# A change to a kernel

A Trainium2 kernel in Tile. Each change is traced through the code before it is run; then its result is given, and at the end why.

## The inputs

The reference program's inputs, by name, type and shape:

~~~text
x: float32 [16, 512, 512]
ctx_768: float32 [16, 120, 384]
g_xattn: float32 [1]
g_ffn: float32 [1]
L0_xattn_Wq: float32 [512, 512]
L0_xattn_bq: float32 [512]
L0_xattn_Wk: float32 [384, 512]
L0_xattn_bk: float32 [512]
L0_xattn_Wv: float32 [384, 512]
L0_xattn_bv: float32 [512]
L0_xattn_Wo: float32 [512, 512]
L0_xattn_bo: float32 [512]
L0_ffn_weight_q: int8 [512, 512]
L0_ffn_weight_scale: float32 [512]
L0_ffn_bias: float32 [512]
~~~

## The kernel

This version passes the check below.

~~~python
from contextlib import ExitStack
import concourse.bass as bass
import concourse.tile as tile
from concourse import mybir, bass_isa
from concourse.masks import make_identity
from concourse._compat import with_exitstack
FP = mybir.dt.float32
HP = mybir.dt.float16
I8 = mybir.dt.int8
I32 = mybir.dt.int32
AF = mybir.ActivationFunctionType
ALU = mybir.AluOpType
AX = mybir.AxisListType
PSUM = bass.MemoryType.PSUM
B, S, D, DC, KV = 16, 512, 512, 384, 120
NS = S // 128
NJ = 4
NG = 4
CQ = D // 128
CK = DC // 128
MAGIC = 12582912.0
MSH = 2.0 ** -15
EXPMASK = 0x7F800000
@with_exitstack
def flamingo(ctx, tc, x, y, g_x, g_f, Wq, bq, Wk, bk, Wv, bv, Wo, bo, w8, wsc, fb, out):
    nc = tc.nc
    act, dve, pool, pe, sp = nc.scalar, nc.vector, nc.gpsimd, nc.tensor, nc.sync
    cp = ctx.enter_context(tc.tile_pool(name="const", bufs=1))
    xp = ctx.enter_context(tc.tile_pool(name="xp", bufs=4))
    fp = ctx.enter_context(tc.tile_pool(name="fp", bufs=2))
    ffp = ctx.enter_context(tc.tile_pool(name="ffp", bufs=4))
    hp = ctx.enter_context(tc.tile_pool(name="hp", bufs=1))
    qsp = ctx.enter_context(tc.tile_pool(name="qsp", bufs=6))
    pp = ctx.enter_context(tc.tile_pool(name="pp", bufs=4))
    op = ctx.enter_context(tc.tile_pool(name="op", bufs=4))
    sm = ctx.enter_context(tc.tile_pool(name="sm", bufs=3))
    ps_s = ctx.enter_context(tc.tile_pool(name="ps_s", bufs=1, space=PSUM))
    ps_o = ctx.enter_context(tc.tile_pool(name="ps_o", bufs=1, space=PSUM))
    ps_g = ctx.enter_context(tc.tile_pool(name="ps_g", bufs=4, space=PSUM))
    x_v = x.rearrange("b (p s) d -> b p s d", s=NS)
    o_v = out.rearrange("b (p s) d -> b p s d", s=NS)
    xt = {}
    def load_x(b):
        xt[b] = xp.tile([128, NS, D], FP, tag="x", name=f"x{b}")
        sp.dma_start(out=xt[b], in_=x_v[b])
    load_x(0)
    wf_q = [pp.tile([128, 2, D], FP, tag="P", name=f"wfq{i}") for i in range(2)]
    for i in range(2):
        act.dma_start(out=wf_q[i], in_=Wq[256 * i : 256 * i + 256, :].rearrange("(c p) n -> p c n", p=128))
    bias3 = cp.tile([128, 3, NJ], FP)
    for i, v in enumerate((bq, bk, bv)):
        act.dma_start(out=bias3[:, i, :], in_=v.rearrange("(j p) -> p j", p=128))
    gates = cp.tile([128, 2], FP)
    act.dma_start(out=gates[:, 0:1], in_=g_x.partition_broadcast(128))
    act.dma_start(out=gates[:, 1:2], in_=g_f.partition_broadcast(128))
    tg = cp.tile([128, 2], FP)
    act.activation(tg, gates, AF.Tanh)
    eps = cp.tile([128, 1], FP)
    pool.memset(eps, 1e-5)
    magic = cp.tile([128, 1], FP)
    pool.memset(magic, MAGIC)
    ident = cp.tile([128, 128], HP)
    make_identity(nc, ident)
    sel = cp.tile([KV, NG, 32], FP)
    pool.memset(sel, 0.0)
    for g in range(NG):
        pool.memset(sel[:, g].rearrange("p (a b) -> p a b", b=NG)[:, :, g : g + 1], 1.0)
    ks = [cp.tile([97, NG, NJ, KV], HP, name=f"ks{i}") for i in range(2)]
    kd = [cp.tile([128, NJ, NG, KV], HP, name=f"kd{i}") for i in range(2)]
    yhl = cp.tile([128, 2, DC], HP)
    for i in range(2):
        pool.memset(ks[i][96:97], -(2.0 ** 15))
        pool.memset(kd[i], 0.0)
    pool.memset(yhl, 0.0)
    stat = cp.tile([128, 8], FP)
    sall = cp.tile([128, 8], FP)
    part = cp.tile([128, 8], FP)
    def amax(dst, src, ax):
        dve.tensor_reduce(dst, src, ax, ALU.max, apply_absolute_value=True)
    for i in range(2):
        amax(part[:, i : i + 1], wf_q[i], AX.XY)
    dve.tensor_tensor(stat[:, 0:1], part[:, 0:1], part[:, 1:2], ALU.max)
    amax(stat[:, 1:2], bias3[:, 0, :], AX.X)
    pool.partition_all_reduce(sall[:, 0:2], stat[:, 0:2], 128, bass_isa.ReduceOp.max)
    def pow2(dst, src):
        dve.tensor_scalar(dst, src, 1e-12, None, ALU.max)
        dve.tensor_single_scalar(dst.bitcast(I32), dst.bitcast(I32), EXPMASK, ALU.bitwise_and)
    tq = cp.tile([128, 1], FP)
    dve.scalar_tensor_tensor(tq, sall[:, 1:2], 1.0 / 512, sall[:, 0:1], ALU.mult, ALU.add)
    p_q = cp.tile([128, 1], FP)
    pow2(p_q, tq)
    s_q = cp.tile([128, 1], FP)
    dve.reciprocal(s_q, p_q)
    dve.tensor_scalar(s_q, s_q, 8.0, None, ALU.mult)
    bq4 = cp.tile([128, NJ], FP)
    dve.tensor_scalar(bq4, bias3[:, 0, :], s_q, 4.0, ALU.mult, ALU.mult)
    w_q = cp.tile([128, 2, CQ, D], HP)
    w_k = cp.tile([128, 2, CK, D], HP)
    w_v = cp.tile([128, 2, CK, D], HP)
    w_o = cp.tile([128, 2, CQ, D], HP)
    def split(wt, c0, n, src, s):
        act.activation(wt[:, 0, c0 : c0 + n, :], src, AF.Copy, scale=s)
        dve.scalar_tensor_tensor(
            wt[:, 1, c0 : c0 + n, :], src, s, wt[:, 0, c0 : c0 + n, :], ALU.mult, ALU.subtract
        )
    for i in range(2):
        split(w_q, 2 * i, 2, wf_q[i], s_q)
    y_f = y.rearrange("b k d -> (b k d)").rearrange("(p f) -> p f", p=128)
    NYF = B * KV * DC // 128
    yp = cp.tile([128, 6], FP)
    for i in range(6):
        yt = qsp.tile([128, NYF // 6], FP, tag="qs", name=f"ys{i}")
        sp.dma_start(out=yt, in_=y_f[:, i * (NYF // 6) : (i + 1) * (NYF // 6)])
        amax(yp[:, i : i + 1], yt, AX.X)
    amax(stat[:, 7:8], yp, AX.X)
    def load_k(w, nm):
        ts = [pp.tile([128, 2, D], FP, tag="P", name=f"wf{nm}{i}") for i in range(2)]
        act.dma_start(out=ts[0], in_=w[0:256, :].rearrange("(c p) n -> p c n", p=128))
        act.dma_start(out=ts[1][:, 0:1, :], in_=w[256:384, :].rearrange("(c p) n -> p c n", p=128))
        return ts
    wf_k = load_k(Wk, "k")
    wf_v = load_k(Wv, "v")
    for i, ts in ((2, wf_k), (4, wf_v)):
        amax(part[:, i : i + 1], ts[0], AX.XY)
        amax(part[:, i + 1 : i + 2], ts[1][:, 0, :], AX.X)
        dve.tensor_tensor(stat[:, i : i + 1], part[:, i : i + 1], part[:, i + 1 : i + 2], ALU.max)
    amax(stat[:, 3:4], bias3[:, 1, :], AX.X)
    amax(stat[:, 5:6], bias3[:, 2, :], AX.X)
    wf_o = [hp.tile([128, 2, D], FP, tag=t, name=f"wfo{i}") for i, t in enumerate(("oh", "ol"))]
    for j in range(NJ):
        for i in range(2):
            act.dma_start(
                out=wf_o[i][32 * j : 32 * j + 32],
                in_=Wo[128 * j + 64 * i : 128 * j + 64 * i + 64, :].rearrange("(g d) n -> d g n", d=32),
            )
    for i in range(2):
        amax(part[:, i : i + 1], wf_o[i], AX.XY)
    dve.tensor_tensor(stat[:, 6:7], part[:, 0:1], part[:, 1:2], ALU.max)
    pool.partition_all_reduce(sall[:, 2:8], stat[:, 2:8], 128, bass_isa.ReduceOp.max)
    pv = cp.tile([128, 6], FP)
    dve.tensor_scalar(pv[:, 0:1], sall[:, 2:3], 1e-12, None, ALU.max)
    dve.tensor_scalar(pv[:, 1:2], sall[:, 4:5], 1e-12, None, ALU.max)
    dve.tensor_scalar(pv[:, 2:4], sall[:, 6:8], 1e-12, None, ALU.max)
    ay = cp.tile([128, 1], FP)
    dve.tensor_scalar(ay, sall[:, 7:8], float(DC), None, ALU.mult)
    dve.scalar_tensor_tensor(pv[:, 4:5], sall[:, 2:3], ay, sall[:, 3:4], ALU.mult, ALU.add)
    dve.scalar_tensor_tensor(pv[:, 5:6], sall[:, 4:5], ay, sall[:, 5:6], ALU.mult, ALU.add)
    pow2(pv, pv)
    iv = cp.tile([128, 6], FP)
    dve.reciprocal(iv, pv)
    s8 = cp.tile([128, 4], FP)
    dve.tensor_scalar(s8, iv[:, 0:4], 8.0, None, ALU.mult)
    s_y = s8[:, 3:4]
    py64 = cp.tile([128, 1], FP)
    dve.tensor_scalar(py64, pv[:, 3:4], 1.0 / 64, None, ALU.mult)
    s_k = cp.tile([128, 1], FP)
    dve.tensor_scalar(s_k, iv[:, 4:5], 2.0 ** 9, None, ALU.mult)
    c_k = cp.tile([128, 1], FP)
    dve.scalar_tensor_tensor(c_k, pv[:, 0:1], py64, s_k, ALU.mult, ALU.mult)
    c_v = cp.tile([128, 1], FP)
    dve.tensor_tensor(c_v, pv[:, 1:2], py64, ALU.mult)
    bks = cp.tile([128, NJ], FP)
    dve.tensor_scalar(bks, bias3[:, 1, :], s_k, None, ALU.mult)
    s_o = cp.tile([128, 1], FP)
    dve.tensor_scalar(s_o, iv[:, 5:6], 2.0 ** 13, None, ALU.mult)
    c_o = cp.tile([128, 1], FP)
    dve.scalar_tensor_tensor(c_o, pv[:, 5:6], 2.0 ** -16, pv[:, 2:3], ALU.mult, ALU.mult)
    dve.tensor_tensor(c_o, c_o, tg[:, 0:1], ALU.mult)
    e_s = cp.tile([128, 1], FP)
    dve.scalar_tensor_tensor(e_s, pv[:, 4:5], (32.0 ** -0.5) / (32.0 * 512.0), p_q, ALU.mult, ALU.mult)
    split(w_k, 0, 2, wf_k[0], s8[:, 0:1])
    split(w_k, 2, 1, wf_k[1][:, 0:1, :], s8[:, 0:1])
    split(w_v, 0, 2, wf_v[0], s8[:, 1:2])
    split(w_v, 2, 1, wf_v[1][:, 0:1, :], s8[:, 1:2])
    for i in range(2):
        split(w_o, 2 * i, 2, wf_o[i], s8[:, 2:3])
    bvb = cp.tile([KV, D], FP)
    act.dma_start(out=bvb, in_=bv.partition_broadcast(KV))
    bob = cp.tile([128, D], FP)
    act.dma_start(out=bob, in_=bo.partition_broadcast(128))
    wsg = cp.tile([128, D], FP)
    act.dma_start(out=wsg, in_=wsc.partition_broadcast(128))
    fbb = cp.tile([128, D], FP)
    act.dma_start(out=fbb, in_=fb.partition_broadcast(128))
    dve.tensor_scalar(bob, bob, tg[:, 0:1], None, ALU.mult)
    dve.tensor_scalar(wsg, wsg, tg[:, 1:2], None, ALU.mult)
    dve.tensor_scalar(fbb, fbb, tg[:, 1:2], None, ALU.mult)
    w8t = pp.tile([128, CQ * D // 4], I32, tag="P", name="w8t")
    act.dma_start(out=w8t.rearrange("p (c n) -> p c n", c=CQ), in_=w8.rearrange("(c p) n -> p c n", p=128))
    w8h = pp.tile([128, CQ * D], HP, tag="P", name="w8h")
    pool.tensor_copy(w8h, w8t.bitcast(I8))
    w_f = cp.tile([128, CQ * CQ, 128], HP)
    sp.dma_start_transpose(w_f, w8h)
    w_fv = w_f.rearrange("p (o i) n -> p i o n", i=CQ)
    def rstd_of(mv, tagp):
        ve = sm.tile([128, NS], FP, tag=tagp + "ve")
        pool.tensor_scalar(ve, mv[:, :, 1], 1e-5, None, ALU.add)
        lg = sm.tile([128, NS], FP, tag=tagp + "lg")
        act.activation(lg, mv[:, :, 1], AF.Ln, bias=eps)
        r0 = sm.tile([128, NS], FP, tag=tagp + "r0")
        act.activation(r0, lg, AF.Exp, scale=-0.5)
        t = sm.tile([128, NS], FP, tag=tagp + "t")
        pool.tensor_tensor(t, r0, r0, ALU.mult)
        pool.tensor_tensor(t, t, ve, ALU.mult)
        pool.tensor_scalar(t, t, -0.5, 1.5, ALU.mult, ALU.add)
        return r0, t
    xT = {}
    def stage_A(b):
        st = sm.tile([128, NS, 6], FP, tag="st1", name="st1")
        mv = sm.tile([128, NS, 2], FP, tag="mv1", name="mv1")
        r4 = sm.tile([128, NS], FP, tag="r4", name="r4")
        box = {}
        items = []
        def stats(s):
            def f():
                dve.bn_stats(st[:, s, :], xt[b][:, s, :])
                dve.bn_aggr(mv[:, s, :], st[:, s, :])
            return f
        def scal():
            for k in ("xh", "xl"):
                box[k] = hp.tile([128, NS, D], HP, tag=k, name=k)
            r0, t = rstd_of(mv, "a")
            dve.scalar_tensor_tensor(r4, r0, 4.0, t, ALU.mult, ALU.mult)
        def norm(s):
            def f():
                xf = ffp.tile([128, D], FP, tag="f", name="xf")
                dve.tensor_scalar(
                    xf, xt[b][:, s, :], mv[:, s, 0:1], r4[:, s : s + 1], ALU.subtract, ALU.mult
                )
                xh, xl = box["xh"], box["xl"]
                act.activation(xh[:, s, :], xf, AF.Copy)
                pool.tensor_tensor(xl[:, s, :], xf, xh[:, s, :], ALU.subtract)
                pool.tensor_tensor(xt[b][:, s, :], xt[b][:, s, :], bob, ALU.add)
            return f
        def tr():
            t = [hp.tile([128, NS * CQ, 128], HP, tag=f"xT{i}", name=f"xT{i}") for i in range(2)]
            sp.dma_start_transpose(t[0], box["xh"].rearrange("p s d -> p (s d)"))
            sp.dma_start_transpose(t[1], box["xl"].rearrange("p s d -> p (s d)"))
            xT[b] = [v.rearrange("d (s c) p -> d c s p", c=CQ) for v in t]
        for s in range(NS):
            items.append((b - 1.55 + 0.05 * s, stats(s)))
        items.append((b - 1.36, scal))
        for s in range(NS):
            items.append((b - 1.34 + 0.08 * s, norm(s)))
        items.append((b - 1.0, tr))
        return items
    V = {}
    kst = {}
    def stage_K(b):
        i = b % 2
        def ld():
            yt = hp.tile([KV, DC], FP, tag="y", name="yt")
            sp.dma_start(out=yt, in_=y[b])
            kst["y", b] = yt
        def sp_():
            yt = kst["y", b]
            act.activation(yhl[0:KV, 0, :], yt, AF.Copy, scale=s_y[0:KV])
            dve.scalar_tensor_tensor(
                yhl[0:KV, 1, :], yt, s_y[0:KV], yhl[0:KV, 0, :], ALU.mult, ALU.subtract
            )
            yT = hp.tile([128, 2, CK, 128], HP, tag="yT", name="yT")
            sp.dma_start_transpose(
                yT.rearrange("d h c p -> d (h c) p"), yhl.rearrange("p h d -> p (h d)")
            )
            kst["yT", b] = yT
        def kproj():
            yT = kst["yT", b]
            pk = ps_g.tile([128, NJ, KV], FP, tag="g", name="pk")
            for j in range(NJ):
                n = 0
                for c in range(CK):
                    for (wi, yi) in ((0, 0), (0, 1), (1, 0)):
                        pe.matmul(
                            pk[:, j, :], w_k[:, wi, c, 128 * j : 128 * j + 128], yT[:, yi, c, 0:KV],
                            start=n == 0, stop=n == 3 * CK - 1,
                        )
                        n += 1
            kf = hp.tile([128, NJ, KV], FP, tag="kf", name="kf")
            dve.scalar_tensor_tensor(
                kf, pk, c_k, bks.unsqueeze(2).to_broadcast([128, NJ, KV]), ALU.mult, ALU.add
            )
            kh = hp.tile([128, NJ, KV], HP, tag="kh", name="kh")
            act.activation(kh, kf, AF.Copy)
            kl = hp.tile([128, NJ, KV], HP, tag="kl", name="kl")
            pool.tensor_tensor(kl, kf, kh, ALU.subtract)
            for g in range(NG):
                r = slice(32 * g, 32 * g + 32)
                sp.dma_start(out=kd[i][r, :, g, :], in_=kh[r])
                sp.dma_start(out=ks[i][0:32, g], in_=kh[r])
                sp.dma_start(out=ks[i][32:64, g], in_=kh[r])
                sp.dma_start(out=ks[i][64:96, g], in_=kl[r])
        def vproj():
            yT = kst["yT", b]
            pvv = ps_g.tile([KV, D], FP, tag="g", name="pvv")
            n = 0
            for c in range(CK):
                for (yi, wi) in ((0, 0), (0, 1), (1, 0)):
                    pe.matmul(
                        pvv, yT[:, yi, c, 0:KV], w_v[:, wi, c, :], start=n == 0, stop=n == 3 * CK - 1
                    )
                    n += 1
            V[b] = fp.tile([KV, D], FP, tag="V", name="V")
            dve.scalar_tensor_tensor(V[b], pvv, c_v[0:KV], bvb, ALU.mult, ALU.add)
        return [(b - 2.0, ld), (b - 1.5, sp_), (b - 1.05, kproj), (b - 0.3, vproj)]
    QS = {}
    qhl = {}
    def stage_Q(b):
        items = []
        qh = fp.tile([128, NJ, S], HP, tag="qh", name="qh")
        ql = hp.tile([128, NJ, S], HP, tag="xl", name="ql")
        qhl[b] = qh
        def proj(j):
            def f():
                pq = ps_g.tile([128, S], FP, tag="g", name="pq")
                n = 0
                for c in range(CQ):
                    for (wi, xi) in ((0, 0), (0, 1), (1, 0)):
                        pe.matmul(
                            pq.rearrange("p (s t) -> p s t", t=128),
                            w_q[:, wi, c, 128 * j : 128 * j + 128], xT[b][xi][:, c],
                            start=n == 0, stop=n == 3 * CQ - 1,
                        )
                        n += 1
                act.activation(qh[:, j, :], pq, AF.Identity, bias=bq4[:, j : j + 1])
                dve.scalar_tensor_tensor(
                    ql[:, j, :], pq, bq4[:, j : j + 1], qh[:, j, :], ALU.add, ALU.subtract
                )
            return f
        def stack():
            for g in range(NG):
                t = qsp.tile([97, NJ, S], HP, tag="qs", name=f"qs{b}_{g}")
                QS[b, g] = t
                r = slice(32 * g, 32 * g + 32)
                sp.dma_start(out=t[0:32], in_=qh[r])
                sp.dma_start(out=t[32:64], in_=ql[r])
                sp.dma_start(out=t[64:96], in_=qh[r])
        for j in range(NJ):
            items.append((b - 0.9 + 0.14 * j, proj(j)))
        items.append((b - 0.45, stack))
        return items
    def stage_C(b):
        i = b % 2
        items = []
        M = sm.tile([128, NS, NG, NJ], FP, tag="M", name="M")
        def mx(j, s):
            def f():
                pm = ps_g.tile([128, NG, KV], FP, tag="g", name="pm")
                pe.matmul(
                    pm, qhl[b][:, j, 128 * s : 128 * s + 128], kd[i][:, j], start=True, stop=True
                )
                dve.tensor_reduce(M[:, s, :, j], pm, AX.X, ALU.max)
            return f
        def row():
            Mh = sm.tile([128, NS, NG * NJ], HP, tag="Mh", name="Mh")
            dve.tensor_scalar(Mh, M.rearrange("p s g j -> p s (g j)"), MSH, None, ALU.mult)
            pmt = ps_g.tile([16, S], FP, tag="g", name="pmt")
            for s in range(NS):
                pe.matmul(pmt[:, 128 * s : 128 * s + 128], Mh[:, s, :], ident, start=True, stop=True)
            mT = hp.tile([16, S], HP, tag="mT", name="mT")
            act.activation(mT, pmt, AF.Copy)
            for g in range(NG):
                sp.dma_start(out=QS[b, g][96:97], in_=mT[4 * g : 4 * g + 4, :])
        for j in range(NJ):
            for s in range(NS):
                items.append((b - 0.7 + 0.14 * j + 0.03 * s, mx(j, s)))
        items.append((b - 0.1, row))
        return items
    den = {}
    Ou = {}
    OT = {}
    def stage_D(b):
        i = b % 2
        items = []
        P = {}
        def sc(g, h):
            def f():
                pss = ps_s.tile([KV, 2, S], FP, tag="s", name="pss")
                for k in range(2):
                    j = 2 * h + k
                    pe.matmul(pss[:, k, :], ks[i][:, g, j, :], QS[b, g][:, j, :], start=True, stop=True)
                P[g, h] = pp.tile([KV, 2, S], FP, tag="P", name="P")
                act.activation(P[g, h], pss, AF.Exp, scale=e_s[0:KV])
            return f
        def av(g):
            def f():
                if g == 0:
                    den[b] = ps_o.tile([128, S], FP, tag="den", name="den")
                po = ps_o.tile([128, S], FP, tag="o", name="po")
                for j in range(NJ):
                    r = slice(32 * j, 32 * j + 32)
                    pe.matmul(po[r], V[b][:, 128 * j + 32 * g : 128 * j + 32 * g + 32],
                              P[g, j // 2][:, j % 2, :], start=True, stop=True,
                              tile_position=(0, 32 * j))
                for j in range(NJ):
                    r = slice(32 * j, 32 * j + 32)
                    pe.matmul(den[b][r], sel[:, g, :], P[g, j // 2][:, j % 2, :],
                              start=g == 0, stop=g == NG - 1, tile_position=(0, 32 * j))
                Ou[b, g] = op.tile([128, S], FP, tag="ou", name="ou")
                act.activation(Ou[b, g], po, AF.Copy, scale=s_o)
            return f
        def rec():
            rc = hp.tile([128, S], FP, tag="rc", name="rc")
            dve.reciprocal(rc, den[b])
            Ou[b, "rc"] = rc
            OT[b] = [hp.tile([128, NG, S], HP, tag=t, name=t) for t in ("oh", "ol")]
        def fin(g):
            def f():
                R = ffp.tile([128, D], FP, tag="f", name="R")
                dve.stream_shuffle(R, Ou[b, "rc"], [g] * 32)
                o = Ou[b, g]
                pool.tensor_tensor(o, o, R, ALU.mult)
                act.activation(OT[b][0][:, g, :], o, AF.Copy)
                pool.tensor_tensor(OT[b][1][:, g, :], o, OT[b][0][:, g, :], ALU.subtract)
            return f
        for g in range(NG):
            for h in range(2):
                items.append((b + 0.24 * g + 0.12 * h, sc(g, h)))
            items.append((b + 0.24 * g + 0.25, av(g)))
        items.append((b + 1.0, rec))
        for g in range(NG):
            items.append((b + 1.02 + 0.04 * g, fin(g)))
        return items
    def stage_W(b):
        items = []
        st = sm.tile([128, NS, 6], FP, tag="st2", name="st2")
        mv = sm.tile([128, NS, 2], FP, tag="mv2", name="mv2")
        am = sm.tile([128, NS], FP, tag="am", name="am")
        nm = sm.tile([128, NS], FP, tag="nm", name="nm")
        xs = sm.tile([128, NS], FP, tag="xs", name="xs")
        qs = sm.tile([128, NS], FP, tag="qsc", name="qsc")
        xc = hp.tile([128, NS, D], FP, tag="xc", name="xc")
        box = {}
        def wo(s):
            def f():
                pw = ps_g.tile([128, D], FP, tag="g", name="pw")
                n = 0
                for g in range(NG):
                    for (oi, wi) in ((0, 0), (0, 1), (1, 0)):
                        pe.matmul(pw, OT[b][oi][:, g, 128 * s : 128 * s + 128], w_o[:, wi, g, :],
                                  start=n == 0, stop=n == 3 * NG - 1)
                        n += 1
                x1 = xt[b][:, s, :]
                dve.scalar_tensor_tensor(x1, pw, c_o, x1, ALU.mult, ALU.add)
                dve.bn_stats(st[:, s, :], x1)
                dve.bn_aggr(mv[:, s, :], st[:, s, :])
                pool.tensor_scalar(nm[:, s : s + 1], mv[:, s, 0:1], -1.0, None, ALU.mult)
                act.activation(xc[:, s, :], x1, AF.Identity, bias=nm[:, s : s + 1])
                amax(am[:, s : s + 1], xc[:, s, :], AX.X)
                pool.tensor_tensor(x1, x1, fbb, ALU.add)
            return f
        def scal():
            box["q"] = hp.tile([128, NS, D], HP, tag="xT0", name="xq")
            r0, t = rstd_of(mv, "w")
            r = sm.tile([128, NS], FP, tag="r2", name="r2")
            pool.tensor_tensor(r, r0, t, ALU.mult)
            a = sm.tile([128, NS], FP, tag="a2", name="a2")
            pool.tensor_tensor(a, am, r, ALU.mult)
            dve.tensor_scalar(a, a, 1e-6, None, ALU.max)
            pool.tensor_scalar(xs, a, 1.0 / 127.0, None, ALU.mult)
            ra = sm.tile([128, NS], FP, tag="ra", name="ra")
            dve.reciprocal(ra, a)
            dve.scalar_tensor_tensor(qs, ra, 127.0, r, ALU.mult, ALU.mult)
        def quant(s):
            def f():
                act.activation(xc[:, s, :], xc[:, s, :], AF.Identity, bias=magic, scale=qs[:, s : s + 1])
                dve.tensor_scalar(box["q"][:, s, :], xc[:, s, :], MAGIC, None, ALU.subtract)
            return f
        def tr():
            box["T"] = hp.tile([128, NS * CQ, 128], HP, tag="xqT", name="xqT")
            sp.dma_start_transpose(box["T"], box["q"].rearrange("p s d -> p (s d)"))
        def ffn(s):
            def f():
                pf = ps_g.tile([128, D], FP, tag="g", name="pf")
                for c in range(CQ):
                    pe.matmul(pf.rearrange("p (o n) -> p o n", n=128), box["T"][:, s * CQ + c, :],
                              w_fv[:, c], start=c == 0, stop=c == CQ - 1)
                t = ffp.tile([128, D], FP, tag="f", name="t")
                dve.scalar_tensor_tensor(t, pf, xs[:, s : s + 1], wsg, ALU.mult, ALU.mult)
                pool.tensor_tensor(xt[b][:, s, :], xt[b][:, s, :], t, ALU.add)
            return f
        def store():
            sp.dma_start(out=o_v[b], in_=xt[b])
        for s in range(NS):
            items.append((b + 1.22 + 0.1 * s, wo(s)))
        items.append((b + 1.61, scal))
        for s in range(NS):
            items.append((b + 1.63 + 0.05 * s, quant(s)))
        items.append((b + 1.85, tr))
        for s in range(NS):
            items.append((b + 1.98 + 0.08 * s, ffn(s)))
        items.append((b + 2.3, store))
        return items
    todo = []
    for b in range(B):
        if b:
            todo.append((b - 2.2, lambda b=b: load_x(b)))
        todo += [(b - 1.56, "A", b), (b - 2.01, "K", b), (b - 0.91, "Q", b), (b - 0.71, "C", b),
                 (b - 0.001, "D", b), (b + 1.21, "W", b)]
    import heapq
    stages = {"A": stage_A, "K": stage_K, "Q": stage_Q, "C": stage_C, "D": stage_D, "W": stage_W}
    h = []
    n = 0
    for it in todo:
        h.append((round(it[0], 5), n, it[1:]))
        n += 1
    heapq.heapify(h)
    while h:
        _, _, it = heapq.heappop(h)
        if callable(it[0]):
            it[0]()
        else:
            for k, f in stages[it[0]](it[1]):
                heapq.heappush(h, (round(k, 5), n, (f,)))
                n += 1
_INS = [
    "x", "ctx_768", "g_xattn", "g_ffn", "L0_xattn_Wq", "L0_xattn_bq", "L0_xattn_Wk", "L0_xattn_bk",
    "L0_xattn_Wv", "L0_xattn_bv", "L0_xattn_Wo", "L0_xattn_bo", "L0_ffn_weight_q",
    "L0_ffn_weight_scale", "L0_ffn_bias",
]
def build(nc, args):
    with tile.TileContext(nc, schedule_with_timeline_sim=True) as tc:
        flamingo(tc, *args)
def kernel(**inputs):
    import numpy as _np
    import concourse.bacc as _bacc
    from concourse.bass_utils import run_bass_kernel_spmd as _run
    nc = _bacc.Bacc("TRN2", target_bir_lowering=False, num_devices=1)
    arrays, args = {}, []
    for name in _INS:
        a = _np.ascontiguousarray(inputs[name])
        if a.dtype.itemsize == 1:
            a = a.view(_np.int32)
        arrays[f"in_{name}_dram"] = a
        args.append(
            nc.dram_tensor(f"in_{name}_dram", a.shape, mybir.dt.from_np(a.dtype), kind="ExternalInput").ap()
        )
    args.append(nc.dram_tensor("out_0_dram", (B, S, D), FP, kind="ExternalOutput").ap())
    build(nc, args)
    r = _run(nc, [arrays], core_ids=[0])
    return r.results[0]["out_0_dram"]
~~~

## The check

Each version is built for the chip and then run in the instruction-level simulator with its race detector on. The run must end, and the outputs must be finite and agree with the reference within bounds. A version can fail by a data race, a semaphore race, a deadlock, NaN or inf, wrong values, a read of memory that it has not written, or a refusal by the build. The simulator fills memory that was never written with NaN and refuses most reads of bytes that still belong to an earlier tile. Tile gives a tile its slot at its first write; tiles of one tag take their slots in the order in which the code first writes them, while other ready work may be reordered; a deadlock over slots is found when the kernel is built.

## Change 1, to the kernel above

~~~diff
--- before.py
+++ after.py
@@ -518,7 +518,7 @@
     "L0_ffn_weight_scale", "L0_ffn_bias",
 ]
 def build(nc, args):
-    with tile.TileContext(nc, schedule_with_timeline_sim=True) as tc:
+    with tile.TileContext(nc) as tc, tc.manual_schedule():
         flamingo(tc, *args)
 def kernel(**inputs):
     import numpy as _np
~~~

### Trace

1. The diff has one hunk, in `build`. `tile.TileContext(nc, schedule_with_timeline_sim=True)` becomes `tile.TileContext(nc)` with `tc.manual_schedule()` entered beside it. No tile, shape, index, operand, tag or buffer count moves. What moves is who decides the order of instructions. The body of `manual_schedule` is not printed; its name says that the order written in the code stands, per engine. Every slot wait must then be met by work that the written order allows to run.

2. Written order: the set-up, then heap pops by rounded key. `load_x(0)` is in the set-up and `load_x(b)` is at b-2.2. The stage items carry their own keys. Each tag is tested by asking whether a tile's first write comes before the last use of the tile whose slot it takes.

3. Tag "P", `bufs=4`: wfq0, wfq1, wfk0, wfk1 fill it. wfv0 and wfv1 displace wfq, whose last read, `split(w_q, ...)`, is written earlier. w8t and w8h displace wfk after `split(w_k, ...)`. In stage D, `sc` writes two tiles per g at b+0.24g and b+0.24g+0.12, and `av` reads them at b+0.24g+0.25. At most four tiles are live even when `sc(g+1,0)` comes at +0.24. This closes.

4. Tag "qs", `bufs=6`: stack(1) at 0.55 takes two free slots and then those of QS[0,0] and QS[0,1], whose last reads are at 0.12 and 0.36. In the middle, stack(8) at 7.55 displaces QS[6,2], QS[6,3], QS[7,0], QS[7,1], last read at 7.36 or earlier. stack(15) at 14.55 has the same spacing. This closes.

5. Further tags. "xl": `xl` is read by `tr` at b-1.0, `ql` is written from b-0.9 and read at b-0.45, and the next `xl` is written at b-0.34. "xT0": for W of b, proj(b+2) ends at b+1.52, `quant` writes from b+1.63, `tr` reads at b+1.85, and A's `tr` of b+3 writes at b+2.0. "oh"/"ol": `fin` starts at b+1.02 and `wo` ends at b+1.52. "den": read at b+1.0, next written at b+1.25. "ou": last used at b+1.14, next written at b+1.25. "V": two slots, last read at b+0.97, displaced at b+1.7. All close.

6. Tag "yT", one slot: `(b - 1.5, sp_)` writes it and `(b - 0.3, vproj)` is its last reader. The transpose for b=1 is at -0.5, while vproj(0) is at -0.3. So SP must wait for work written later. Is that a cycle? vproj(0) is on PE, and PE's work between them (proj(3) at -0.48, mx of j=2 and 3) needs xT(0), qh and kd, whose SP transfers were all issued earlier. The `stack` at -0.45 is delayed behind the waiting transpose but feeds none of that. With separate engine queues the wait is met. A builder that allots slots strictly in one global order would already stop here; that is not shown.

7. Tag "x", `bufs=4`: x0 to x3 are loaded in the set-up and at -1.2, -0.2 and 0.8. x4 is loaded by `sp.dma_start(out=xt[b], in_=x_v[b])` at 4-2.2 = 1.8 and needs x0's slot. Who last uses x0? `pool.tensor_tensor(xt[b][:, s, :], xt[b][:, s, :], t, ALU.add)` in `ffn` at 1.98 to 2.22, and `sp.dma_start(out=o_v[b], in_=xt[b])` at 2.3.

8. Can x0 be released while SP stands at x4's load? The store that releases it is on SP too, at 2.3, behind the load. Even `ffn(0)` needs `box["T"]`, made by `sp.dma_start_transpose(box["T"], ...)` on SP at 1.85, again behind. By the Trainium skill's overview, each engine has its own instruction stream and program counter, and the DMA page says a semaphore wait for a DMA happens on the issuing sequencer before dispatch. So SP holds at the load, and neither transpose nor store is issued. The cycle is load x4 → release of x0 → store 0 → SP past load x4.

9. Could the old version avoid it? With reordering, the load of x4 waits for its slot while the other ready SP work, transpose and store included, goes ahead. The change takes exactly that away. No second failure class turns up: arithmetic, operands and space are unchanged.

10. Ranking: the x4 cycle is certain in any schedule that keeps SP's written order; the yT inversion could be met earlier only by a stricter builder, and with the same kind of failure. The forecast is a deadlock over slots, most likely found at build.

Verdict before the run: it deadlocks (chance of passing: 4 in 100).

### Result

The version deadlocked.

~~~text
DeadlockException: Deadlock detected!
Tile x4_1387 (needed by I-1388, InstDMACopy from kernel.py::45) is waiting for a slot of tag 'x' of pool 'xp' (bufs=4); all of that tag's slots are held by x0_93, x1_309, x2_560, x3_896.
If the tiles on a line above must be live at the same time, raise bufs= for their tag or give some of them another tag.
  line 538, in kernel: build(nc, args)
  line 521, in build: with tile.TileContext(nc) as tc, tc.manual_schedule():
~~~

## Trying a fix

Steps 7 and 8 found this fault. The message matches them: x4_1387, needed by I-1388 at kernel.py::45, finds all four slots of 'x' held by x0_93, x1_309, x2_560 and x3_896. A repair that keeps SP's written order must write each load after the store that frees its slot. Moving the key does so without the space of a fifth buffer.

~~~diff
--- before.py
+++ after.py
@@ -494,5 +494,5 @@
     for b in range(B):
         if b:
-            todo.append((b - 2.2, lambda b=b: load_x(b)))
+            todo.append((b - 1.65, lambda b=b: load_x(b)))
         todo += [(b - 1.56, "A", b), (b - 2.01, "K", b), (b - 0.91, "Q", b), (b - 0.71, "C", b),
                  (b - 0.001, "D", b), (b + 1.21, "W", b)]
~~~

`store` of b-4 has key b-1.7, so the load at b-1.65 follows it, and `stats(0)` at b-1.55 still follows the load. No tile grows. The remaining risk is the yT inversion: SP waits at b-1.5 for `vproj` of b-1 at b-1.3, and the stack that frees "xl" for Pool stands behind. Nothing that this vproj needs comes from SP work written after that wait, so it should close. A stricter hidden order rule is the main doubt. Chance of passing: 85 in 100.

The patched version passed the check.

The run confirms that `b - 1.65` cures the fault for the check; the patched version was not run on a chip. The written order stays. What is given up is part of the load's lead: it is now written 0.10 before `stats(0)` instead of 0.65, and waits for the store of b-4. The "yT" inversion raised in the forecast remains and was met, so nothing else needed mending.

## Why change 1 failed

Under a written order, a tile's first write must not stand on a queue ahead of work that the release of its slot needs on that same queue. The keys and the message give this; the body of `manual_schedule` is not printed. Before the change, Tile's own ordering of the instructions protected the line `todo.append((b - 2.2, lambda b=b: load_x(b)))`: other ready work could go ahead of the waiting load.

On a chip. The build stops while the instructions are being ordered, so no program exists and nothing reaches a chip.

The trace in hindsight. The forecast was right. Steps 7 and 8 decided it and hold. Step 6 has a false detail: "(proj(3) at -0.48, mx of j=2 and 3)" is said to lie between -0.5 and -0.3. For b=0 the j=3 items run from -0.28 to -0.19, after vproj(0); those in the interval are j=1 at -0.50 and -0.47 and j=2 at -0.42 to -0.33. The conclusion does not depend on it: the `yT` inversion (-0.5 before -0.3) also stands in the patched version, which passes, so that doubt is settled for the check. Step 1 took the meaning of `manual_schedule` from its name, and steps 2, 8 and 9 rest on it; the message bears it out.

To carry over. When a kernel goes from reordering to its written order, check for each slot-sharing tag that a new tile's first write is not issued ahead of the old tile's last use on the same queue, or ahead of work on that queue that this last use depends on, directly or through the waits and the written order of other queues.
